# A change to a kernel

A Trainium2 kernel in Tile. Each change is traced through the code before it is run; then its result is given, and at the end why.

## The reference

~~~python
import numpy as np
import jax
import jax.numpy as jnp
def _softmax(x, axis=-1):
    return jax.nn.softmax(x, axis=axis)
def _gelu(x):
    return jax.nn.gelu(x, approximate=True)
def _silu(x):
    return jax.nn.silu(x)
def _sigmoid(x):
    return jax.nn.sigmoid(x)
def _layernorm(x, axis=-1, eps=1e-05):
    m = jnp.mean(x, axis=axis, keepdims=True)
    v = jnp.var(x, axis=axis, keepdims=True)
    return (x - m) / jnp.sqrt(v + eps)
def _scatter_add(tgt, idx, src, axis=0):
    return tgt.at[idx].add(src)
def _segment_sum(src, seg, n):
    return jax.ops.segment_sum(src, seg, n)
kernel_name = 'mk_cond_resid_d1_seqx_r2_f87d8e'
def setup_inputs(seed: int=0):
    np.random.seed(seed)
    _w = jnp.asarray
    def _rec_inputs():
        import jax
        import jax.numpy as jnp
        _rk = jax.random.key(seed)
        x = -7.109e-05 + 0.9999 * jax.random.normal(jax.random.fold_in(_rk, 1), (128, 128, 1024), jnp.float32)
        _lenS = 128 - jax.random.randint(jax.random.fold_in(_rk, 7), (128,), 0, max(1, 128 // 4) + 1, jnp.int32)
        _lenS2 = 128 - jax.random.randint(jax.random.fold_in(_rk, 8), (128,), 0, max(1, 128 // 4) + 1, jnp.int32)
        itok_B_0_7 = jax.random.randint(jax.random.fold_in(_rk, 11), (128,), 0, 8, jnp.int32)
        return (x, itok_B_0_7)
    x, itok_B_0_7 = _rec_inputs()
    def _L0_cond_setup():
        import jax, jax.numpy as jnp
        import numpy as np
        B, C, D, T, N_SUBJECTS = (128, 128, 128, 1024, 8)
        key = jax.random.key(seed)
        kx, ks, kw = jax.random.split(key, 3)
        x = jax.random.normal(kx, (B, C, T), dtype=jnp.float32)
        subjects = jax.random.randint(ks, (B,), 0, N_SUBJECTS, dtype=jnp.int64)
        weights = jax.random.normal(kw, (N_SUBJECTS, C, D), dtype=jnp.float32) * (1.0 / C ** 0.5)
        return {'x': x, 'subjects': subjects, 'weights': weights}
    _L0_cond_all = _L0_cond_setup()
    _L0_cond_in = {k: v for k, v in _L0_cond_all.items() if k in ('weights',)}
    del _L0_cond_all
    return {'x': x, 'itok_B_0_7': itok_B_0_7, 'L0_cond_weights': _L0_cond_in['weights']}
def reference(x, itok_B_0_7, L0_cond_weights):
    import jax
    import jax.numpy as jnp
    def _L0_cond_ref(x, subjects, weights):
        import jax, jax.numpy as jnp
        import numpy as np
        B, C, D, T, N_SUBJECTS = (128, 128, 128, 1024, 8)
        w = weights[subjects]
        out = jnp.einsum('bct,bcd->bdt', x, w)
        return out
    x = x + _L0_cond_ref(x, itok_B_0_7, L0_cond_weights)
    return x
_drawn_inputs = setup_inputs
def setup_inputs(seed=0):
    import zlib
    import numpy as np
    out = dict(_drawn_inputs(seed))
    spreads = {}
    factors = {}
    for name, (base, spread) in spreads.items():
        noise = np.random.default_rng([zlib.crc32(name.encode()), seed]).standard_normal(out[name].shape)
        drawn = base * np.exp(spread * noise) if base else spread * noise
        out[name] = jnp.asarray(drawn.astype(out[name].dtype))
    for name, factor in factors.items():
        out[name] = (out[name] * factor).astype(out[name].dtype)
    return out
~~~

## The kernel

This version passes the check below.

~~~python
from contextlib import ExitStack
import concourse.bass as bass
import concourse.tile as tile
from concourse import mybir
from concourse._compat import with_exitstack
F32 = mybir.dt.float32
I32 = mybir.dt.int32
ALU = mybir.AluOpType
G = 2
H = 2
N = 512
SLOTS = 12
W_SLOTS = 4
P_SLOTS = 2
R = 16
DMA = 16
IDLE = 3
ROWS = 4
QUEUES = {mybir.EngineType.SP: "qSPDynamicHW", mybir.EngineType.Activation: "qActDynamicHW"}
def transfer(nc, engine, out, in_):
    later, nc._always_lower_symbolic_ap = nc._always_lower_symbolic_ap, False
    ins, outs = engine.lower_ap_dma(in_), engine.lower_ap_dma(out)
    nc._always_lower_symbolic_ap = later
    return engine.add_instruction(
        mybir.InstDMACopy(
            name=nc.get_next_instruction_name(),
            engine=engine.engine,
            ins=ins,
            outs=outs,
            mode="Copy",
            cce_op=ALU.bypass,
            queue=QUEUES[engine.engine],
        )
    )
@with_exitstack
def kernel_body(
    ctx: ExitStack,
    tc: tile.TileContext,
    x: bass.AP,
    subjects: bass.AP,
    weights: bass.AP,
    out: bass.AP,
):
    nc = tc.nc
    B, C, T = x.shape
    S, _, D = weights.shape
    NT = B // (G * H)
    def sbuf(name, *shape, dtype=F32):
        return ctx.enter_context(nc.sbuf_tensor(name, list(shape), dtype)).ap()
    given, near, wrap, index = (
        sbuf(name, 1, B, dtype=I32) for name in ("given", "near", "wrap", "index")
    )
    w_all = sbuf("w_all", C, S, D)
    ws = [sbuf(f"w{i}", C, 1, D) for i in range(W_SLOTS)]
    zeros = sbuf("zeros", C, N)
    xs = [sbuf(f"x{i}", C, H * G, T) for i in range(SLOTS)]
    ps = [
        ctx.enter_context(nc.psum_tensor(f"ps{i}", [D, G, T], F32)).ap() for i in range(P_SLOTS)
    ]
    s_given = tc.alloc_semaphore("s_given")
    s_wall = tc.alloc_semaphore("s_wall")
    s_index = tc.alloc_semaphore("s_index")
    s_zeros = tc.alloc_semaphore("s_zeros")
    s_copied = tc.alloc_semaphore("s_copied")
    s_product = tc.alloc_semaphore("s_product")
    s_added = tc.alloc_semaphore("s_added")
    s_pair = [[tc.alloc_semaphore(f"s_pair{i}_{h}") for h in range(H)] for i in range(SLOTS)]
    s_first = tc.alloc_semaphore("s_first")
    def emptied(i, h):
        turns = i // SLOTS
        return (DMA * G + (DMA if h == H - 1 else 0)) * turns
    def loaded(i, q):
        if i + q == 0:
            return s_first, DMA
        h = q // G
        return s_pair[i % SLOTS][h], emptied(i, h) + (DMA if i + h == 0 else DMA * G)
    def load(engine, i, q):
        k, h = i % SLOTS, q // G
        transfer(
            nc,
            engine,
            xs[k][:, q, :],
            x[i * H * G + q].rearrange("(a r) t -> a (r t)", r=ROWS),
        ).then_inc(s_first if i + q == 0 else s_pair[k][h], DMA)
    def store(i, q0, q1):
        k, b = i % SLOTS, i * H * G
        transfer(
            nc,
            nc.scalar,
            out[b + q0 : b + q1].rearrange("g d t -> d g t"),
            xs[k][:, q0:q1, :].rearrange("d (o g) t -> d o (g t)", g=min(G, q1 - q0)),
        ).then_inc(s_first if i + q1 == 1 else s_pair[k][(q1 - 1) // G], DMA)
    with tc.tile_critical():
        nc.scalar.dma_start(given, subjects.rearrange("(o b) -> o b", o=1)).then_inc(s_given, DMA)
        nc.vector.memset(zeros, 0.0).then_inc(s_zeros, 1)
        nc.tensor.wait_ge(s_zeros, 1)
        for _ in range(IDLE):
            nc.tensor.matmul(
                ps[P_SLOTS - 1][:, G - 1, :N], zeros[:, :D], zeros, start=True, stop=True
            )
        nc.vector.wait_ge(s_given, DMA)
        nc.vector.tensor_scalar(near, given, -S, S - 1, ALU.max, ALU.min).then_inc(s_index, 1)
        nc.vector.wait_ge(s_index, 1)
        nc.vector.tensor_scalar(wrap, near, 0, S, ALU.is_lt, ALU.mult).then_inc(s_index, 1)
        nc.vector.wait_ge(s_index, 2)
        nc.vector.tensor_tensor(index, near, wrap, ALU.add).then_inc(s_index, 1)
        nc.gpsimd.wait_ge(s_index, 3)
        load(nc.sync, 0, 0)
        nc.sync.dma_start(w_all, weights.rearrange("s c d -> c s d")).then_inc(s_wall, DMA)
        for i in range(NT):
            k = i % SLOTS
            if i == SLOTS:
                nc.sync.wait_ge(s_first, 2 * DMA)
                nc.sync.wait_ge(s_pair[0][0], emptied(i, 0))
            if i >= SLOTS:
                nc.sync.wait_ge(s_pair[k][H - 1], emptied(i, H - 1))
            for q in range(H * G):
                if i + q:
                    load(nc.sync, i, q)
        units = [(0, g, g + 1) for g in range(G)]
        units += [(j // H, j % H * G, (j % H + 1) * G) for j in range(1, NT * H)]
        for u, (i, q0, q1) in enumerate(units):
            k, j = i % SLOTS, i * H + q0 // G
            p = ps[j % P_SLOTS]
            ahead = j < P_SLOTS
            if ahead:
                nc.tensor.wait_ge(*loaded(i, q0))
            for q in range(q0, q1):
                b = i * H * G + q
                if b % R == 0:
                    _, subject = nc.values_load_multi_w_load_instructions(
                        index[0:1, b : b + R],
                        engines=[mybir.EngineType.Pool],
                        min_val=0,
                        max_val=S - 1,
                        skip_runtime_bounds_check_because="the index is clamped on the chip above",
                    )
                if b == 0:
                    nc.gpsimd.wait_ge(s_wall, DMA)
                if not ahead and q == q0:
                    nc.gpsimd.wait_ge(s_added, u - P_SLOTS + 1)
                copy = nc.gpsimd.tensor_copy(
                    ws[b % W_SLOTS], w_all[:, bass.ds(subject[b % R], 1), :]
                )
                if not ahead and q == q0:
                    copy.wait_op(*loaded(i, q0), "sem-ge")
            copy.then_inc(s_copied, 1)
            nc.tensor.wait_ge(s_copied, u + 1)
            for q in range(q0, q1):
                for t in range(0, T, N):
                    mm = nc.tensor.matmul(
                        p[:, q % G, t : t + N],
                        ws[(i * H * G + q) % W_SLOTS][:, 0, :],
                        xs[k][:, q, t : t + N],
                        start=True,
                        stop=True,
                    )
            mm.then_inc(s_product, 1)
            mine = xs[k][:, q0:q1, :]
            nc.vector.wait_ge(s_product, u + 1)
            nc.vector.tensor_tensor(
                mine, p[:, q0 % G : q0 % G + q1 - q0, :], mine, ALU.add
            ).then_inc(s_added, 1)
            if i == 0 or q1 == H * G:
                nc.scalar.wait_ge(s_added, u + 1)
                store(i, q0 if i == 0 else 0, q1)
    with tc.tile_critical():
        for i in range(NT - SLOTS, NT):
            nc.sync.wait_ge(s_pair[i % SLOTS][H - 1], emptied(i + SLOTS, H - 1))
_INS = ["x", "itok_B_0_7", "L0_cond_weights"]
_OUTS = [((128, 128, 1024), "float32")]
def kernel(**inputs):
    import numpy as _np
    import concourse.bacc as _bacc
    import concourse.tile as _tile
    from concourse import mybir as _mybir
    from concourse.bass_utils import run_bass_kernel_spmd as _run
    nc = _bacc.Bacc("TRN2", target_bir_lowering=False, num_devices=1)
    arrays, args = {}, []
    for name in _INS:
        a = _np.ascontiguousarray(inputs[name])
        arrays[f"in_{name}_dram"] = a
        args.append(nc.dram_tensor(f"in_{name}_dram", a.shape, _mybir.dt.from_np(a.dtype), kind="ExternalInput").ap())
    for i, (shape, dtype) in enumerate(_OUTS):
        dt = _mybir.dt.from_np(_np.dtype(dtype))
        args.append(nc.dram_tensor(f"out_{i}_dram", shape, dt, kind="ExternalOutput").ap())
    with _tile.TileContext(nc) as tc:
        kernel_body(tc, *args)
    r = _run(nc, [arrays], core_ids=[0])
    return r.results[0]["out_0_dram"]
~~~

## The check

Each version is built for the chip and then run in the instruction-level simulator with its race detector on. The run must end, and the outputs must be finite and agree with the reference within bounds. A version can fail by a data race, a semaphore race, a deadlock, NaN or inf, wrong values, a read of memory that it has not written, or a refusal by the build. The simulator fills memory that was never written with NaN and refuses most reads of bytes that still belong to an earlier tile. Tile gives a tile its slot at its first write; tiles of one tag take their slots in the order in which the code first writes them, while other ready work may be reordered; a deadlock over slots is found when the kernel is built.

## Change 1, to the kernel above

~~~diff
--- before.py
+++ after.py
@@ -54,6 +54,7 @@
     ws = [sbuf(f"w{i}", C, 1, D) for i in range(W_SLOTS)]
     zeros = sbuf("zeros", C, N)
     xs = [sbuf(f"x{i}", C, H * G, T) for i in range(SLOTS)]
+    x0, w0 = sbuf("x_first", C, T), sbuf("w_first", C, 1, D)
     ps = [
         ctx.enter_context(nc.psum_tensor(f"ps{i}", [D, G, T], F32)).ap() for i in range(P_SLOTS)
     ]
@@ -65,23 +66,14 @@
     s_product = tc.alloc_semaphore("s_product")
     s_added = tc.alloc_semaphore("s_added")
     s_pair = [[tc.alloc_semaphore(f"s_pair{i}_{h}") for h in range(H)] for i in range(SLOTS)]
-    s_first = tc.alloc_semaphore("s_first")
     def emptied(i, h):
         turns = i // SLOTS
         return (DMA * G + (DMA if h == H - 1 else 0)) * turns
     def loaded(i, q):
-        if i + q == 0:
-            return s_first, DMA
         h = q // G
         return s_pair[i % SLOTS][h], emptied(i, h) + (DMA if i + h == 0 else DMA * G)
-    def load(engine, i, q):
-        k, h = i % SLOTS, q // G
-        transfer(
-            nc,
-            engine,
-            xs[k][:, q, :],
-            x[i * H * G + q].rearrange("(a r) t -> a (r t)", r=ROWS),
-        ).then_inc(s_first if i + q == 0 else s_pair[k][h], DMA)
+    def load(to, b):
+        return transfer(nc, nc.sync, to, x[b].rearrange("(a r) t -> a (r t)", r=ROWS))
     def store(i, q0, q1):
         k, b = i % SLOTS, i * H * G
         transfer(
@@ -89,7 +81,8 @@
             nc.scalar,
             out[b + q0 : b + q1].rearrange("g d t -> d g t"),
             xs[k][:, q0:q1, :].rearrange("d (o g) t -> d o (g t)", g=min(G, q1 - q0)),
-        ).then_inc(s_first if i + q1 == 1 else s_pair[k][(q1 - 1) // G], DMA)
+        ).then_inc(s_pair[k][(q1 - 1) // G], DMA)
+    nc.sync.dma_start(x0, x[0])
     with tc.tile_critical():
         nc.scalar.dma_start(given, subjects.rearrange("(o b) -> o b", o=1)).then_inc(s_given, DMA)
         nc.vector.memset(zeros, 0.0).then_inc(s_zeros, 1)
@@ -105,19 +98,17 @@
         nc.vector.wait_ge(s_index, 2)
         nc.vector.tensor_tensor(index, near, wrap, ALU.add).then_inc(s_index, 1)
         nc.gpsimd.wait_ge(s_index, 3)
-        load(nc.sync, 0, 0)
         nc.sync.dma_start(w_all, weights.rearrange("s c d -> c s d")).then_inc(s_wall, DMA)
         for i in range(NT):
             k = i % SLOTS
             if i == SLOTS:
-                nc.sync.wait_ge(s_first, 2 * DMA)
                 nc.sync.wait_ge(s_pair[0][0], emptied(i, 0))
             if i >= SLOTS:
                 nc.sync.wait_ge(s_pair[k][H - 1], emptied(i, H - 1))
             for q in range(H * G):
                 if i + q:
-                    load(nc.sync, i, q)
-        units = [(0, g, g + 1) for g in range(G)]
+                    load(xs[k][:, q, :], i * H * G + q).then_inc(s_pair[k][q // G], DMA)
+        units = [(0, 1, G)]
         units += [(j // H, j % H * G, (j % H + 1) * G) for j in range(1, NT * H)]
         for u, (i, q0, q1) in enumerate(units):
             k, j = i % SLOTS, i * H + q0 // G
@@ -127,15 +118,15 @@
                 nc.tensor.wait_ge(*loaded(i, q0))
             for q in range(q0, q1):
                 b = i * H * G + q
-                if b % R == 0:
+                if b % R == 0 or b == 1:
                     _, subject = nc.values_load_multi_w_load_instructions(
-                        index[0:1, b : b + R],
+                        index[0:1, b - b % R : b - b % R + R],
                         engines=[mybir.EngineType.Pool],
                         min_val=0,
                         max_val=S - 1,
                         skip_runtime_bounds_check_because="the index is clamped on the chip above",
                     )
-                if b == 0:
+                if b == 1:
                     nc.gpsimd.wait_ge(s_wall, DMA)
                 if not ahead and q == q0:
                     nc.gpsimd.wait_ge(s_added, u - P_SLOTS + 1)
@@ -145,6 +136,8 @@
                 if not ahead and q == q0:
                     copy.wait_op(*loaded(i, q0), "sem-ge")
             copy.then_inc(s_copied, 1)
+            if u == P_SLOTS - 1:
+                nc.gpsimd.tensor_copy(w0, w_all[:, bass.ds(subject[0], 1), :])
             nc.tensor.wait_ge(s_copied, u + 1)
             for q in range(q0, q1):
                 for t in range(0, T, N):
@@ -167,6 +160,11 @@
     with tc.tile_critical():
         for i in range(NT - SLOTS, NT):
             nc.sync.wait_ge(s_pair[i % SLOTS][H - 1], emptied(i + SLOTS, H - 1))
+    p = ps[0][:, 0, :]
+    for t in range(0, T, N):
+        nc.tensor.matmul(p[:, t : t + N], w0[:, 0, :], x0[:, t : t + N], start=True, stop=True)
+    nc.vector.tensor_tensor(x0, p, x0, ALU.add)
+    nc.scalar.dma_start(out[0], x0)
 _INS = ["x", "itok_B_0_7", "L0_cond_weights"]
 _OUTS = [((128, 128, 1024), "float32")]
 def kernel(**inputs):
~~~

### Trace

1. The hunks, in order.
- Hunk 1: new SBUF tensors `x0` [128, 1024] fp32 and `w0` [128, 1, 128] fp32.
- Hunk 2: `s_first` is removed; `loaded` loses its `i + q == 0` case; `load(to, b)` always issues on `nc.sync`.
- Hunk 3: `store` always increments `s_pair[k][(q1 - 1) // G]`; `nc.sync.dma_start(x0, x[0])` is added before the first critical section, with no semaphore.
- Hunk 4: `load(nc.sync, 0, 0)` and the wait on `s_first` go; unit (0,0,1) goes, so every `u` drops by one.
- Hunk 5: subject registers are also loaded at `b == 1`; the `s_wall` wait moves to `b == 1`.
- Hunk 6: a GpSimd copy into `w0` at `u == 1`, with no increment.
- Hunk 7: a tail outside any critical section: two matmuls into `ps[0][:, 0, :]`, an add into `x0`, a store to `out[0]`.

2. SBUF space per partition: `xs` 12 × 16384 = 196608; `w_all` 4096; `ws` 4 × 512 = 2048; `zeros` 2048; four index rows 4 × 512 = 2048. The sum is 206848. The new tensors add 4096 + 512, giving 211456. The Trainium skill, "SBUF — State Buffer", gives 224 KiB active less a 16 KiB descriptor scratch, about 208 KiB = 212992 bytes. All sizes are multiples of 512, so about 1,400 bytes remain. It fits. PSUM is unchanged: 2 × 8 KiB.

3. New numbering. NT = 32. Before: u = j + 1 for j ≥ 1. Now u=0 is (0,1,2) with j=0, u=1 is (0,2,4) with j=1, u=2 is (1,0,2) with j=2, and u = j up to 63. `ahead` holds for u = 0, 1.

4. The wait `nc.gpsimd.wait_ge(s_added, u - P_SLOTS + 1)` is untouched, so its meaning shifts. Before, u=3 (j=2) waited for 2, which covered both adds of j=0, that is j − 2. Now u=2 waits for 1, the add of u=0, again j − 2. In the middle, u=30 waits for 29, the add of u=28, the last reader of `ps[0]`. The last, u=63, waits for 62, the add of u=61 on `ps[1]`. The matmuls wait on `s_copied >= u + 1`, behind that wait, so PSUM reuse is ordered.

5. `ws` slots. u=0 writes `ws[1]`; u=1 writes `ws[2]`, `ws[3]`; u=2 writes `ws[0]`, `ws[1]`. Can u=2 overwrite `ws[1]` under the matmuls of u=0? It waits for `s_added >= 1`, which follows `s_product >= 1`. Unit u uses slots (2u, 2u+1) mod 4, shared only with u − 2, and the same wait covers that.

6. `s_pair[0][0]`. Increments: load q=1 gives 16. `store(0, 1, 2)` has (2−1)//2 = 0 and gives 32. TensorE waits `loaded(0, 1)` = 0 + 16; the store lies behind that product, so only the load can meet it. At i=12 sync waits `emptied(12, 0)` = 32, which needs both. Loads q=0,1 of i=12 bring 64, and `loaded(12, 0)` = 32 + 32 = 64. At i=24: `emptied` = 64, `loaded` = 96. The counts agree with the increments.

7. `s_pair[0][1]`: loads q=2,3 give 32 = `loaded(0, 2)`; `store(0, 2, 4)` gives 48 = `emptied(12, 1)`. The removed wait on `s_first` guarded the store from `xs[0][:, 0, :]`. That column is now neither written nor read at i=0: the adds use `1:2` and `2:4`, and the stores use the same ranges. Its first write is the load at i=12, so nothing lost its guard. The final waits for i = 20..31 ask for 96 (k = 8..11, two turns of 48) and 144 (k = 0..7, three turns); both totals are reached.

8. PSUM at the start. u=0 writes `ps[0][:, 1, :]`, banks 2 and 3 of the tensor, and the add reads `p[:, 1:2, :]`. `ps[0][:, 0, :]` is first written at u=2 and not read earlier. The idle matmuls into `ps[1][:, 1, :512]` are overwritten by u=1 with `start=True` on the same engine.

9. Registers. At b=1 the slice is `index[0:1, 0:16]`, issued after `nc.gpsimd.wait_ge(s_index, 3)`. `subject[1]` serves b=1. At u=1 (b = 2, 3) the list still holds rows 0..15, since the next load is at b=16, so `subject[0]` is the subject of batch 0. The `s_wall` wait at b=1 precedes the first GpSimd copy and so every later one.

10. The `w0` copy and its neighbours on GpSimd. Before it: the copy into `ws[3]`; after it: the wait on `s_added` and the copy into `ws[0]`. The Trainium skill, "GPSIMD Engine Reference", warns that consecutive Pool instructions are no barrier between cores. The three copies only read `w_all`, written by a DMA that was waited for, and write three different tensors. No Pool instruction reads `w0`. Both operands are in SBUF, fp32, 128 partitions, which is legal.

11. Is `w0` complete before the tail matmul reads it? The copy has no increment of its own. The same page says that a core starts the next instruction as soon as it finishes its share and that an instruction completes when all eight cores are done. The copies of u=2 and later increment `s_copied`, and TensorE waits up to 64 before its last unit, so the tail matmul lies behind completions of later copies on every core. Besides, the critical section is one scheduling unit that writes `w0`, and the matmul stands outside, where Tile generates the waits.

12. The load of `x0` is outside the critical sections, and so are its readers. Tile tracks read-after-write from access history and generates the semaphores for such instructions: load → matmul, matmul → add, add → store. The code that does this for tensors made by `nc.sbuf_tensor` rather than a pool is not printed. `x0` is fully written by the DMA, [128, 1024] from `x[0]`.

13. The tail's write to `ps[0][:, 0, :]`. Its last reader is the add of u=62. Could the tail matmul land in banks 0 and 1 while that add reads them? TensorE's last wait inside is `s_copied >= 64`, behind `s_added >= 62`, which covers only the adds up to u=61. The hand-written waits do not close it. The order comes from the section being atomic for scheduling and from Tile's dependency of the outside matmul on the section that accesses `ps[0]`.

14. Values. `matmul(p, w0[:, 0, :], x0)` gives w[s0].T @ x[0], with N = 512 per bank and start and stop set, in fp32 as the other units. The add takes one PSUM input and writes `x0` exactly in place. Since C = D = 128, x0[d, t] + p[d, t] is the reference row. `out[0]` is written once, and batches 1, 2..3 and 4..127 come from `store`.

15. Weighing. Space fits with about 1,400 bytes spare, semaphore counts match, and no unwritten byte is read. The riskiest new access is the tail matmul into `ps[0][:, 0, :]` against the add of u=62; it is closed by the end of `with tc.tile_critical():`, which puts the tail under Tile's own dependencies. If that tracking missed these tensors, a data race would show first. The forecast is a pass.

Verdict before the run: it passes the check (chance of passing: 77 in 100).

### Result

The version passed the check.

## Why change 1 passed

A near version failed with a data race:

~~~text
RaceCondition: Single-core race (core 0)
READ(x_first) without proper synchronization with prior op WRITE(x_first) that updates DMAHW1_49 to 16, but this READ only waited on DMAHW1_49 >= 0. Both are SDMA packets (numbered per (queue, engine) ring, over the whole run, in the order their producers registered them): prior is packets on HWDGE queue of SP (qSPDynamicHW) engines 0,1,2,3,4,5,6,7,8,9,10,11,12,13,14,15 (#0 on engine 0); current is packets on HWDGE queue of Activation (qActDynamicHW) engines 0,1,2,3,4,5,6,7,8,9,10,11,12,13,14,15 (#0 on engine 0): different DMA queues, and nothing but a waited semaphore orders packets across qu [cut]
[cut]
~~~

From that version to this one:

~~~diff
--- before.py
+++ after.py
@@ -83,5 +83,5 @@
             xs[k][:, q0:q1, :].rearrange("d (o g) t -> d o (g t)", g=min(G, q1 - q0)),
         ).then_inc(s_pair[k][(q1 - 1) // G], DMA)
-    load(x0, 0)
+    nc.sync.dma_start(x0, x[0])
     with tc.tile_critical():
         nc.scalar.dma_start(given, subjects.rearrange("(o b) -> o b", o=1)).then_inc(s_given, DMA)
@@ -165,5 +165,5 @@
         nc.tensor.matmul(p[:, t : t + N], w0[:, 0, :], x0[:, t : t + N], start=True, stop=True)
     nc.vector.tensor_tensor(x0, p, x0, ALU.add)
-    transfer(nc, nc.scalar, out[0], x0)
+    nc.scalar.dma_start(out[0], x0)
 _INS = ["x", "itok_B_0_7", "L0_cond_weights"]
 _OUTS = [((128, 128, 1024), "float32")]
~~~

The weakest place was `x0`, whose load, add and store stand outside `tc.tile_critical()` with no hand-written semaphore. It holds because both DMAs use the builder's own call, `nc.sync.dma_start(x0, x[0])` and `nc.scalar.dma_start(out[0], x0)`, for which Tile generates the waits.

The near version issued both through `transfer`. Its message names a write of `x_first` on `qSPDynamicHW` and a read on `qActDynamicHW`, which match `load(x0, 0)` and `transfer(nc, nc.scalar, out[0], x0)`. The write raises `DMAHW1_49` to 16, but the read waited only for `>= 0`.

The deciding rule comes from the message: only a waited semaphore orders packets across queues. The Trainium skill, "DMA: Bandwidth & Descriptors", agrees that a DMA reading what an earlier DMA wrote must be issued after a wait on that DMA's completion.

`transfer` sets `nc._always_lower_symbolic_ap` to `False` and lowers its operands at once, which likely hides `x0` from Tile's dependency tracking; that code is not printed. Which of the two replacements would suffice alone is not run.

The passing kernel still uses `transfer`, but only inside the critical section, where `.then_inc(s_pair[k][...], DMA)` and the waits from `loaded`, `emptied` and `s_added` order each call. The pass is a simulator result; a chip run is not run.

The trace in hindsight. Step 12 decided it, resting on tracking code that is not printed, as did step 13 and the end of step 11. It missed that the order depends on `dma_start` rather than `transfer`: the near version's DMAs also stood outside the sections and raced.

Step 5's "shared only with u − 2" is false: `ws` slots recur in every unit of the same parity, and `s_added >= u - 1` covers all earlier ones. The other numbers recount correctly, including 211456 bytes and the waits for 96 and 144.

The result settles, for the simulator, step 12's doubt over `nc.sbuf_tensor` tensors and step 13's over `ps[0]`. Step 15 ranked the PSUM write riskiest; the observed race was on `x0`.

To carry over. When a change moves a DMA out of a hand-synchronised `tile_critical` block, check how it is issued. A helper that builds the instruction itself, as `transfer` does, may get no automatic wait, so look for either the builder's `dma_start` or an explicit wait on the producer's completion semaphore.
